# A change to a kernel

A Trainium2 kernel in raw Bass. Each change is traced through the code before it is run; then its result is given, and at the end why.

## The inputs

The reference program's inputs, by name, type and shape:

~~~text
L0_attn_x: float32 [8, 512, 128]
L0_attn_Wg: float32 [128, 128]
L0_attn_bg: float32 [128]
L0_attn_Wi: float32 [128, 128]
L0_attn_bi: float32 [128]
L0_attn_A: float32 [128]
L0_attn_Bp: float32 [128]
L0_attn_Cp: float32 [128]
L0_attn_Dp: float32 [128]
L0_attn_gamma: float32 [128]
L0_attn_beta: float32 [128]
L0_attn_Wfg: float32 [128, 128]
L0_attn_bfg: float32 [128]
L0_attn_Wfu: float32 [128, 128]
L0_attn_bfu: float32 [128]
L0_attn_Wfd: float32 [128, 128]
L0_attn_bfd: float32 [128]
L0_attn_Wo: float32 [128, 128]
L0_attn_bo: float32 [128]
L0_ffn_Wg: float32 [128, 12]
L0_ffn_Wup: float32 [12, 128, 512]
L0_ffn_bup: float32 [12, 512]
L0_ffn_Wdown: float32 [12, 512, 128]
L0_ffn_bdown: float32 [12, 128]
~~~

## The kernel

This version passes the check below. Parts that the changes do not touch are left out, as marked.

~~~python
from contextlib import ExitStack
import concourse.bass as bass
from concourse import mybir
F32 = mybir.dt.float32
BF16 = mybir.dt.bfloat16
F16 = mybir.dt.float16
U32 = mybir.dt.uint32
I32 = mybir.dt.int32
ALU = mybir.AluOpType
ACT = mybir.ActivationFunctionType
AX = mybir.AxisListType
P = 128
D = 128
HID = 512
# ... lines 15 to 17 left out
K = 3
T = 4096
NTT = T // P
NS = NTT // 4
NPH = 4
SEQS = ((0, 1, 2, 3), (4, 5, 6, 7), (0, 1, 2), (3, 4, 5, 6, 7))
AT = tuple(4 * s[0] for s in SEQS)
NT = tuple(4 * len(s) for s in SEQS)
FULL = K * NT[0] + E
NTL = (FULL, K * NTT + E - 1 - FULL) + tuple((K * n * P + E * (P - 1)) // P for n in NT[2:])
NG = tuple((n + 3) // 4 for n in NTL)
TILE0 = tuple(sum(NTL[:n]) for n in range(NPH))
GROUP0 = tuple(sum(NG[:n]) for n in range(NPH))
MT, ML = max(NT), max(NTL)
HS = 3
FRONT = (HS, 3, 2, 3)
GA = tuple(-((E * (P - 1) - (K * (AT[1] * (n == 1) + 4 * f) - FULL * (n == 1)) * P) // P) // 4 for n, f in enumerate(FRONT))
NA = tuple(4 * g for g in GA)
MID = NA[1] + K * (AT[1] + 4) + E - FULL
GM = -((E * (P - 1) - K * NT[0] * P) // P) // 4
NM = 4 * GM
# ... lines 39 to 45 stand in the diff
NW = 3
NXL = 3
NYS = 4
# ... lines 49 to 55 left out
TILES = [(n, k) for n in range(NPH) for k in range(NTL[n])]
GROUPS = [(n, g) for n in range(NPH) for g in range(NG[n])]
NI = len(TILES)
NSC = 8
def size(n, g):
    return min(4, NTL[n] - 4 * g)
# ... lines 62 to 117 left out
TABLES_A = [("V", "A0", 0), ("V", "A1", 1), ("V", "A2", 2)]
TABLES_B = [("V", "Z0", 0), ("A", "Z", 1), ("V", "Z1", 1), ("V", "Z2", 2), ("V", "Z2'", 3), ("V", "Z3", 3), ("V", "Y0", 4), ("V", "Y1", 5),
            ("V", "Y2", 6), ("V", "Y3", 7)]
# ... lines 121 to 126 stand in the diff
    def put(engines, i, kind, s, p):
        for x in engines:
# ... lines 129 to 135 left out
    for s in range(NS):
        for engines, kind, at in CHAIN:
            put(engines, TILE0[1] + at[s], kind, s, 1)
# ... lines 139 to 208 left out
def ring():
    used, last = {}, {}
    free, now, n = [0] * 4, -1, 0
    def take(step, count):
        nonlocal n
        for u in range(count):
            b = min(range(4), key=lambda x: (free[x], (x - n) % 4))
            used.setdefault(step, []).append((4 + b, last.get(b)))
            last[b] = (step, u)
            free[b] = emptied(now, step, u) + 1
# ... lines 219 to 224 stand in the diff
            if next_group(i) is not None:
                take(("X", next_group(i), 0), 1)
# ... lines 227 to 229 left out
USED, LAST = ring()
AIR = 6
def pool_dmas():
# ... lines 233 to 244 left out
    for kind, s in POOL:
        n, q = listed(s, 1 if kind == "K" else 0)
# ... lines 247 to 253 stand in the diff
        j["k", x] = len(j)
    return j
NTH = pool_dmas()
BY_PE = ((3, 0, 4), (5, 0, 4), (7, 0, 2))
class Tick:
    def __init__(self, sem):
        self.sem, self.n = sem, 0
    def on(self, i):
        i.then_inc(self.sem, 1)
        self.n += 1
        return self.n
def macaron_kernel(nc, a, out):
    with ExitStack() as ctx:
        def sb(name, shape, dt=F32):
            return ctx.enter_context(nc.sbuf_tensor(name, shape, dt))
        def sem(name):
            return ctx.enter_context(nc.semaphore(name))
        psum = [ctx.enter_context(nc.psum_tensor(f"ps{i}", [P, 512], F32)) for i in range(8)]
# ... lines 272 to 277 left out
        yk = nc.dram_tensor("yk", [K * NT[3] * P, D], F32, kind="Internal").ap()
# ... lines 279 to 282 left out
        X = sb("X", [P, NTT, D])
        XN = sb("XN", [P, NTT, DXW])
# ... lines 285 to 290 left out
        ident = sb("ident", [P, P])
        LT = sb("LT", [P, P], BF16)
        ones = sb("ones", [P, P], BF16)
        ioei, ioe = sb("ioei", [P, EX], I32), sb("ioe", [P, EX])
        capi, cap = sb("capi", [P, EX], I32), sb("cap", [P, EX])
        ioci, ioc = sb("ioci", [P, NTT], I32), sb("ioc", [P, NTT])
# ... lines 297 to 303 stand in the diff
        V, IX, WHO = sb("V", [P, NTT, 8]), sb("IX", [P, NTT, 8], U32), sb("WHO", [P, NTT, K])
        OH16 = sb("OH16", [P, NTT, K, E], BF16)
# ... lines 306 to 326 left out
        gl = sb("gl", [P, 1])
        one = sb("one", [P, EX])
        pad = sb("pad", [P, DXW])
# ... lines 330 to 343 left out
        dV, eV = sb("dV", [P, MT, K]), sb("eV", [P, MT, K])
        sV, rV = sb("sV", [P, MT]), sb("rV", [P, MT])
        WK = sb("WK", [P, NTT, K])
        SX = [None] + [sb(f"SX{n}", [P, K, NT[n]], U32) for n in range(1, NPH)]
        RC = [None, None] + [sb(f"RC{n}", [P, 2, E]) for n in range(2, NPH)]
# ... lines 349 to 357 left out
        EF = [None] + [sb(f"EF{n}", [P, NTL[n]]) for n in range(1, NPH)]
        eB, eD, eW, eR = ([sb(f"{x}{n}", [1, NTL[n]], U32) for n in range(NPH)] for x in ("eB", "eD", "eW", "eR"))
# ... lines 360 to 370 stand in the diff
        TE = [b[:, :].bitcast(F16)[:, 0:4 * K * NA[0]].rearrange("p (t k i) -> p t k i", k=K, i=NA[0])
              for b in tg[0:4] + ag[0:4]]
        s_x = [sem(f"s_x{i}") for i in range(NS)]
        s_wg, s_v, s_bur, s_bor, s_b3, s_wdn, s_bd = (sem(n) for n in (
            "s_wg", "s_v", "s_bur", "s_bor", "s_b3", "s_wdn", "s_bd"))
        s_dv, s_pool = sem("s_dv"), sem("s_pool")
        s_iota, s_id, s_lt, s_cst, s_bp, s_ac, s_but, s_bu, s_wcp = (sem(n) for n in (
            "s_iota", "s_id", "s_lt", "s_cst", "s_bp", "s_ac", "s_but", "s_bu", "s_wcp"))
        s_xn, s_tp, s_te, s_lg, s_m, s_ct, s_sx, s_taba, s_tab, s_dV, s_eV, s_sy, s_ep = (sem(n) for n in (
            "s_xn", "s_tp", "s_te", "s_lg", "s_m", "s_ct", "s_sx", "s_taba", "s_tab", "s_dV", "s_eV", "s_sy", "s_ep"))
        s_l0, s_wc, s_xna, s_xnb, s_xnc, s_m0, s_ct0, s_sl0, s_ck, s_end, s_tab0, s_or, s_os, s_oh, s_ot, s_inv, s_sg = (
            sem(n) for n in ("s_l0", "s_wc", "s_xna", "s_xnb", "s_xnc", "s_m0", "s_ct0", "s_sl0", "s_ck", "s_end", "s_tab0",
                             "s_or", "s_os", "s_oh", "s_ot", "s_inv", "s_sg"))
        s_x1 = [sem(f"s_x1{j}") for j in range(4)]
        s_air = [sem(f"s_air{j}") for j in range(AIR)]
        s_xp0, s_xh0 = sem("s_xp0"), sem("s_xh0")
        s_pad = [None] + [sem(f"s_pad{n}") for n in range(1, NPH)]
        s_wup, s_wt0 = sem("s_wup"), sem("s_wt0")
        s_xl = [sem(f"s_xl{i}") for i in range(NXL)]
        s_xp, s_xh, s_row, s_up, s_h, s_dn, s_Y = (sem(n) for n in (
            "s_xp", "s_xh", "s_row", "s_up", "s_h", "s_dn", "s_Y"))
        s_ys = [sem(f"s_ys{i}") for i in range(NYS)]
        s_cb = [sem(f"s_cb{q}") for q in range(4)]
        s_l1, s_l2, s_n1, s_t1, s_e1, s_g2, s_i2, s_a2, s_c1, s_du, s_c2, s_t3, s_l3, s_n3 = (sem(n) for n in (
            "s_l1", "s_l2", "s_n1", "s_t1", "s_e1", "s_g2", "s_i2", "s_a2", "s_c1", "s_du", "s_c2", "s_t3", "s_l3", "s_n3"))
        s_t4, s_e4, s_g5, s_i5, s_a5, s_u5, s_wp, s_wt, s_wo, s_wb, s_p7, s_X = (sem(n) for n in (
# ... lines 397 to 402 stand in the diff
        def drained(use):
            (kind, s, p), u = use
            r, c = rank(s, p), s + 1
            if kind == "X":
                n, g = GROUPS[s]
                return (s_xh0, single(n, 4 * g + p) + 1) if 4 * g < singles(n) else (s_xh, s - n - 1)
            return {"T": (s_te, r), "L": (s_m, r), "K": (s_sx, s + 2), "KA": (s_ck, 2), "KB": (s_sl0, 2),
                    "IA": (s_sg, 1), "IB": (s_sg, 2), "KC": (s_sl0, 3), "IC": (s_sg, 3), "A1": (s_e1, c), "A2": ((s_a2, c), (s_c1, 2 * c - 1))[u % 2],
                    "A3": (s_n3, c), "A4": (s_e4, c), "A5": ((s_a5, s_u5)[u % 2], c), "A7": (s_X, c), "W0": (s_wt, 1),
                    "W1": (s_wb, 2), "B": (s_bu, 1), "WC": (s_wc, 2)}[kind]
# ... lines 413 to 416 left out
        def through(j):
            return landings(range(max(0, j - AIR + 1), j + 1))
        def landed(m):
            n, g = GROUPS[m]
            if n == 0:
                return landings([NTH["x", k] for k in range(4 * g, 4 * g + size(n, g))])
            return [(s_xl[m % NXL], 16 * sum(size(*GROUPS[x]) for x in range(NG[0], m + 1)
                                             if x % NXL == m % NXL and GROUPS[x][1]))]
# ... lines 425 to 431 left out
        def scattered(n, count):
            return through(NTH["s", n, 4 * K * count - 1])
# ... lines 434 to 437 left out
        def stored(m):
            n, g = GROUPS[m]
            if n < 3:
                return [(s_ys[m % NYS], 16 * sum(len(homes(*GROUPS[x])) * (2 if GROUPS[x][1] == NG[GROUPS[x][0]] - 1 else 1)
                                                 for x in range(m % NYS, m + 1, NYS)))]
            return landings([NTH["k", k] for k in range(4 * g, 4 * g + size(n, g))])
# ... lines 444 to 449 left out
        def _(e):
            pad_at = {}
            def load_x(q):
                e.dma_start(X[:, 4 * q:4 * q + 4, :], xv[:, 4 * q:4 * q + 4, :]).then_inc(s_x[q], 16)
# ... lines 454 to 462 left out
            for q in SEQS[0]:
# ... lines 464 to 467 left out
            e.dma_start(BD[:], a["ffn_bdown"].rearrange("(o e) d -> o (e d)", o=1).to_broadcast([P, E * D])
                        ).then_inc(s_bd, 16)
            e.wait_ge(s_cst, 1)
            for to, signal in ((xna, s_xna), (xnb, s_xnb), (xnc, s_xnc)):
                e.dma_start(to[ZERO:ZERO + 1, :], pad[0:1, 0:D]).then_inc(signal, 16)
            e.dma_start(xna[NF * P:ZERO, :].rearrange("(t p) d -> p t d", p=P),
# ... lines 474 to 479 stand in the diff
                            XN[:, 4 * s:4 * b, 0:D]).then_inc(signal, 16)
            for q in range(HS):
                e.wait_ge(s_xn, q + 1)
                spread_rows(xna, q, q + 1, s_xna)
            def load_rows(m):
                n, g = GROUPS[m]
                e.wait_ge(*tables_of(n, g))
                at = table(e, eR, n, g, ROWS - P)
                if g == 0:
                    for w in scattered(n, FRONT[n]):
# ... lines 490 to 494 left out
                e.wait_ge(s_xp, m - NXL + 1)
                if n == 3 and g >= NXL:
                    e.wait_ge(s_row, g - NXL + 1)
                for j in range(size(n, g)):
                    e.dma_start(xl[m % NXL][:, j, 0:DX[n]], xs[n][bass.ds(at[j], P), :]
                                ).then_inc(s_xl[m % NXL] if g else s_x1[j], 16)
            def pads(n, x):
# ... lines 502 to 508 left out
                for j in (0, 1):
                    e.dma_start(xs[n][bass.ds(pad_at[2 * (x % 2) + j], P), :], pad[:, 0:DX[n]]).then_inc(s_pad[n], 16)
# ... lines 511 to 514 left out
            def store_y(m):
                n, g = GROUPS[m]
                e.wait_ge(s_Y, TILE0[n] + 4 * g + size(n, g))
                for to, at in homes(n, g):
                    e.dma_start(ys[to].rearrange("(j p) d -> p j d", p=P)[:, 4 * at:4 * at + size(n, g), :],
                                Ys[m % NYS][:, 0:size(n, g), :]).then_inc(s_ys[m % NYS], 16)
            def store(g, a=0, b=4):
                e.dma_start(ov[:, 4 * g + a:4 * g + b, :], X[:, 4 * g + a:4 * g + b, :]).then_inc(s_out, 16)
            load_down(4, E)
            for q in SEQS[1]:
                load_x(q)
            for n in vec:
                e.dma_start(vec[n][:], a["attn_" + n].rearrange("(p o) -> p o", o=1)).then_inc(s_v, 16)
# ... lines 528 to 533 stand in the diff
                    spread_rows(xnc, 0, 4, s_xnc)
                if i == 14:
                    e.wait_ge(s_xn, NS)
# ... lines 537 to 546 left out
                m = GROUP0[n] + k // 4
                if n and k % 4 == 0 and k // 4 + 2 < NG[n]:
# ... lines 549 to 551 left out
                if n + 1 < NPH and k in (NTL[n] - 4, NTL[n] - 3):
                    load_rows(GROUP0[n + 1] + k - (NTL[n] - 4))
            def load_y(q):
                src = yk.rearrange("(p t k) d -> p t k d", t=NT[3], k=K)
                e.dma_start(YL[q], src[:, 4 * q:4 * q + 4, :, :]).then_inc(s_fy[q], 16)
# ... lines 557 to 570 stand in the diff
            e.wait_ge(s_fin, 4)
            store(4)
            e.wait_ge(s_fe, 2)
# ... lines 574 to 582 left out
        def _(e):
# ... lines 584 to 603 left out
            def gather_x(k):
# ... lines 605 to 611 left out
                if m >= NXL:
                    e.wait_ge(s_xp, m - NXL + 1)
# ... lines 614 to 619 left out
            def scatter_x(s, p, x):
# ... lines 621 to 627 left out
                e.indirect_dma_start(
                    xs[n], bass.IndirectOffsetOnAxis(SX[n][:, k, t:t + 1], 0), XN[:, AT[n] + t, 0:DX[n]], None).then_inc(s_air[j % AIR], 16)
            def gather_y(n, t, k):
# ... lines 631 to 633 left out
                if k == 0 and (t == 0 or n == 1 and t == 4):
                    done = GROUP0[1] + MID // 4 if n == 1 and t == 0 else GROUP0[n + 1]
                    for m in range(done - NYS, done):
                        for w in stored(m):
# ... lines 638 to 641 left out
                j = NTH["y", n, K * t + k]
                e.wait_ge(*landing(j - AIR))
                e.indirect_dma_start(
                    YG[:, (AT[n] + t) % 16, k, :], None, ys[n][0:(NTL[0] - NM + MID) * P] if n == 1 and t < 4 else ys[n],
# ... lines 646 to 651 stand in the diff
                e.wait_ge(*landing(j - AIR))
                e.indirect_dma_start(
                    yk, bass.IndirectOffsetOnAxis(row[g % NROW][:, k % 4:k % 4 + 1], 0),
                    Ys[(GROUP0[n] + g) % NYS][:, k % 4, :], None,
# ... lines 656 to 661 left out
            for k in range(NTL[0] - AHEAD):
                gather_x(k + AHEAD)
                while done < SCATTERED[k]:
                    scatter_x(SEQS[1][done // (4 * K)], 0, done % (4 * K))
                    done += 1
            while done < K * NT[1]:
                scatter_x(SEQS[1][done // (4 * K)], 0, done % (4 * K))
                done += 1
            for kind, s in POOL:
# ... lines 671 to 673 left out
                else:
                    n, q = listed(s, 0)
                    for t in range(4 * q, 4 * q + 4):
# ... lines 677 to 683 stand in the diff
                scatter_y(x)
        @block.tensor
        def _(e):
            wd_at = {}
            def bank(step, u=0):
                b, before = USED[step][u]
                if before:
                    e.wait_ge(*drained(before))
                return psum[b]
            def turn4(ps, src):
                for j in range(4):
                    i = e.transpose(ps[:, j * P:(j + 1) * P], src[j], ident[:])
                return i
            def side(step):
# ... lines 698 to 700 left out
                if kind == "T":
                    e.wait_ge(*((s_X, c) if p else (s_x[s], 16)))
                    turn4(bank(step), [X[:, 4 * s + j, :] for j in range(4)]).then_inc(s_tp, 1)
                elif kind == "TF":
                    e.wait_ge(s_x[s], 16)
                    turn4(psum[s], [X[:, 4 * s + j, :] for j in range(4)]).then_inc(s_tp, 1)
# ... lines 707 to 710 left out
                elif kind == "B":
                    e.wait_ge(s_bur, 16)
                    e.transpose(bank(step)[:, 0:E * C], bur[:], ident[0:E * C, 0:E * C]).then_inc(s_but, 1)
# ... lines 714 to 720 left out
                elif kind in ("KA", "KB", "KC"):
# ... lines 722 to 728 left out
                    if kind == "KC":
                        e.matmul(ct[:, (t + 1) * E:(t + 2) * E], ones[:], mc[:, :, 4 * FRONT[1] - 1], start=True, stop=True,
                                 skip_group_check=True)
                        e.matmul(ct[:, (t + 2) * E:(t + 3) * E], ones[:], mc[:, :, 3], start=True, stop=True, skip_group_check=True)
                    e.matmul(ct[:, t * E:(t + 1) * E], ones[:], mc[:, :, t - 1], start=True, stop=True,
                             skip_group_check=True).then_inc(s_ct0, 1)
# ... lines 735 to 747 left out
                elif kind == "K":
# ... lines 749 to 754 left out
                    e.matmul(ct[:, 4 * E:5 * E], ones[:], MC[q][:, :, 3], start=True, stop=True,
                             skip_group_check=True).then_inc(s_ct, 1)
# ... lines 757 to 773 left out
                elif kind == "W0":
                    e.wait_ge(s_v, 16 * (len(vec) + len(wat)))
                    e.transpose(bank(step)[:, 0:D], wat["Wfd"][:], ident[:]).then_inc(s_wp, 1)
                elif kind == "W1":
# ... lines 778 to 780 left out
                    e.matmul(wo[0:1, D:2 * D], vec["bfd"][:, 0:1], wat["Wo"][:], start=True, stop=True,
                             skip_group_check=True).then_inc(s_wo, 1)
# ... lines 783 to 793 left out
            def turn_x(m):
                n, g = GROUPS[m]
                ps = bank(("X", m, 0))
                for w in landed(m):
                    e.wait_ge(*w)
                for j in range(size(n, g)):
                    i = e.transpose(ps[:, j * P:(j + 1) * P], xl[m % NXL][:, j, 0:D], ident[:])
                i.then_inc(s_xp, 1)
                e.wait_ge(*tables_of(n, g))
                for j, v in enumerate(table(e, eW, n, g, HID * (E - 1))):
                    wd_at[(m, j)] = v
            def turn_first(n, x):
                m, j = GROUP0[n] + x // 4, x % 4
                ps = bank(("X", m, j))
                e.wait_ge(*(first_landed(n, x)))
                e.transpose(ps[:, 0:P], xl[m % NXL][:, j, 0:D], ident[:]).then_inc(s_xp0 if j < 3 else s_xp, 1)
                if j == 0:
# ... lines 811 to 816 stand in the diff
            def up(i):
                n, k = TILES[i]
                m, j = GROUP0[n] + k // 4, k % 4
# ... lines 820 to 827 left out
            def down(i):
# ... lines 829 to 835 left out
                if u >= 2 and j == 0:
                    e.wait_ge(s_Y, DRAINS[u - 2][-1] + 1)
# ... lines 838 to 853 left out
            for i in range(NI):
# ... lines 855 to 860 left out
                    down(x)
                if next_group(i) is not None:
# ... lines 863 to 871 stand in the diff
                    i = e.matmul(ps.rearrange("p (t d) -> p t d", d=D), ident[:], YL[s - 3][:, a0:b0, k, :],
                                 start=False, stop=(k == K - 1))
                i.then_inc(s_fp, 1)
        @block.scalar
        def _(e):
            b_at, wu_at = {}, {}
            def weights_at(m):
                n, g = GROUPS[m]
# ... lines 880 to 882 left out
            def weight(i):
                n, k = TILES[i]
                if i >= NW:
                    e.wait_ge(s_up, i - NW + 1)
                e.activation(WT[i % NW][:], WU[:, :, bass.ds(wu_at.pop((GROUP0[n] + k // 4, k % 4)), D)], ACT.Copy
                             ).then_inc(s_wt0, 1)
            def side(step):
# ... lines 890 to 892 left out
                ps = [psum[b] for b, _ in USED.get(step, [])]
                if kind == "B":
                    e.wait_ge(s_but, 1)
                    e.activation(BU[:], ps[0][:, 0:E * C], ACT.Copy).then_inc(s_bu, 1)
                elif kind == "TF":
                    e.wait_ge(s_tp, s + 1)
                    e.activation(sT[q][:], psum[s][:], ACT.Copy).then_inc(s_te, 1)
                elif kind == "T":
                    e.wait_ge(s_tp, r)
                    e.activation(sT[q][:], ps[0][:], ACT.Copy).then_inc(s_te, 1)
# ... lines 903 to 910 left out
                elif kind == "N":
                    if p == 0:
                        e.wait_ge(s_l0, 1 if s < HS else 2 if s in SEQS[0] else 3)
# ... lines 914 to 919 left out
                elif kind == "A1":
                    e.wait_ge(s_t1, c)
                    e.activation(sT[q][:], ps[0][:], ACT.Copy).then_inc(s_e1, 1)
                elif kind in ("A2", "A5"):
# ... lines 924 to 927 left out
                    e.activation(ag[q][:], ps[0][:], ACT.Identity, bias=whole[:, 0:1]).then_inc(
                        s_a2 if kind == "A2" else s_a5, 1)
                elif kind == "C2":
                    e.wait_ge(s_c1, 2 * c)
                    e.activation(ag[q][:], tg[q][:], ACT.Copy, scale=cD[:, 0:1]).then_inc(s_du, 1)
# ... lines 933 to 943 left out
                elif kind == "W0":
                    e.wait_ge(s_wp, 1)
                    e.activation(wfdT[:], ps[0][:, 0:D], ACT.Copy).then_inc(s_wt, 1)
                elif kind == "W1":
                    e.wait_ge(s_wo, 1)
                    e.wait_ge(s_wb, 1)
                    e.activation(wfo[:], ps[0][:, 0:D], ACT.Copy, scale=0.5).then_inc(s_wb, 1)
                elif kind == "KA":
                    e.wait_ge(s_sl0, 1)
                    e.activation(CT[:, 0:NF, :].rearrange("p t e -> p (t e)"), ps[0][:, 0:NF * E], ACT.Copy).then_inc(s_ck, 1)
                    e.activation(c3[:], ps[0][:, NF * E:(NF + 1) * E], ACT.Copy).then_inc(s_ck, 1)
                elif kind == "RS":
                    for t in range(NSC):
                        e.wait_ge(s_or, t // 2 + 1)
                        e.activation(PO[:, t, :, :], PO[:, t, :, :], ACT.Copy, scale=tok[:, t:t + 1]).then_inc(s_os, 1)
                elif kind == "GL":
                    e.activation(gl[:], gl[:], ACT.Gelu)
                elif kind == "Z":
                    n = s
                    e.wait_ge(s_dV, n + 1)
                    e.activation(eV[:, 0:NT[n]], dV[:, 0:NT[n]], ACT.Exp).then_inc(s_eV, 1)
                    e.activation(gl[:], gl[:], ACT.Gelu)
            def turn_x(m):
# ... lines 967 to 974 left out
                e.activation(xT[m % 2][:, 0:w], psum[USED[("X", m, 0)][0][0]][:, 0:w], ACT.Copy).then_inc(s_xh, 1)
            def turned_over(m):
                n, g = GROUPS[m]
                e.wait_ge(s_up, TILE0[n] + 4 * g + size(n, g))
            def turn_first(n, x):
# ... lines 980 to 987 left out
                e.activation(xT[m % 2][:, j * P:(j + 1) * P], psum[USED[("X", m, j)][0][0]][:, 0:P], ACT.Copy
                             ).then_inc(s_xh0, 1)
            def gelu(i):
                n, k = TILES[i]
                b = b_at.pop((GROUP0[n] + k // 4, k % 4))
                e.wait_ge(s_up, i + 1)
                if i >= 3:
                    e.wait_ge(s_dn, i - 2)
                for c in range(C):
# ... lines 997 to 1002 stand in the diff
                side(step)
            e.wait_ge(s_bu, 1)
# ... lines 1005 to 1008 left out
            for i in range(NI):
                n, k = TILES[i]
# ... lines 1011 to 1017 left out
                if k < 2 and n:
                    m = GROUP0[n] - 1
                    g, last = NG[n - 1] - 1, size(n - 1, NG[n - 1] - 1) - 1
                    a, b = (0, last) if k == 0 else (last, last + 1)
                    e.wait_ge(s_Y, TILE0[n] - 1 + k)
                    for to, at in homes(n - 1, g):
                        e.dma_start(ys[to].rearrange("(j p) d -> p j d", p=P)[:, 4 * at + a:4 * at + b, :],
                                    Ys[m % NYS][:, a:b, :]).then_inc(s_ys[m % NYS], 16)
                if weights_next(i) is not None:
                    weights_at(weights_next(i))
                if i + NW < NI:
                    weight(i + NW)
                if next_group(i) is not None:
# ... lines 1031 to 1036 stand in the diff
                for k in range(K):
                    for j in range(a0, b0):
                        y = YL[s - 3][:, j, k, :]
                        i = e.activation(y, y, ACT.Copy, scale=WK[:, 4 * s + j, k:k + 1])
                    i.then_inc(s_fs, 1)
            def summed(x):
                s, a0, b0 = BY_PE[x]
                e.wait_ge(s_fp, x + 1)
# ... lines 1045 to 1050 stand in the diff
            summed(1)
            summed(2)
        @block.vector
        def _(e):
# ... lines 1055 to 1113 left out
            def side(step):
                kind, s, p = step
                q, r, c = s % NR, rank(s, p), s + 1
                ps = [psum[b] for b, _ in USED.get(step, [])]
# ... lines 1118 to 1130 left out
                elif kind == "L":
                    lg = ps[0]
                    v, ix = V[:, 4 * s:4 * s + 4, :], IX[:, 4 * s:4 * s + 4, :]
# ... lines 1134 to 1138 left out
                    for j in range(4):
                        i = e.max_index(ix[:, j, :], v[:, j, :], lg[:, j * E:(j + 1) * E])
                    dv.on(i)
                    e.wait_ge(s_dv, dv.n)
                    dv.on(e.tensor_tensor(
                        OH[:, q], ix[:, :, 0:K].rearrange("p t (k o) -> p k t o", o=1).to_broadcast([P, K, 4, E]),
                        ioe[:, 0:E].rearrange("p (a o e) -> p a o e", a=1, o=1).to_broadcast([P, K, 4, E]), ALU.is_equal))
# ... lines 1146 to 1148 left out
                    dv.on(e.tensor_tensor(M[q][:].rearrange("p e t -> p t e"), M01[:], OH[:, q, 2], ALU.add))
                    e.wait_ge(s_dv, dv.n)
# ... lines 1151 to 1157 stand in the diff
                    before = RC[n][:, (x - 1) % 2, :] if x else cap[:, 0:E]
                    e.wait_ge(s_ct, c)
                    dv.on(e.tensor_tensor(
                        SL2[:], ct[:, 0:4 * E].rearrange("p (t e) -> p t e", e=E),
                        before.rearrange("p (o e) -> p o e", o=1).to_broadcast([P, 4, E]), ALU.add))
                    dv.on(e.tensor_tensor(RC[n][:, x % 2, :], ct[:, 4 * E:5 * E], before, ALU.add))
                    e.wait_ge(s_dv, dv.n - 1)
                    dv.on(e.tensor_tensor(
                        tk[:, :, :, :].rearrange("p k t e -> p k (t e)"),
                        OH[:, q].rearrange("p k t e -> p k (t e)"),
                        SL2[:, :, :].rearrange("p t e -> p (t e)").rearrange("p (o n) -> p o n", o=1).to_broadcast(
# ... lines 1169 to 1206 left out
                elif kind == "A7":
                    e.wait_ge(s_p7, c)
                    x4 = X[:, 4 * s:4 * s + 4, :]
                    e.tensor_tensor(x4, x4, ps[0][:, :].rearrange("p (t d) -> p t d", d=D), ALU.add).then_inc(s_X, 1)
                elif kind == "W1":
                    e.wait_ge(s_bor, 16)
                    e.wait_ge(s_wo, 1)
                    e.tensor_tensor(bor[0][:], bor[0][:], ps[0][0:1, D:2 * D], ALU.add).then_inc(s_wb, 1)
# ... lines 1215 to 1439 left out
            def tile_hot(q, a, b):
                e.tensor_tensor(
                    TE[q][:, :, :, 0:b - a].rearrange("p t k i -> p (t k) i"),
                    iotp[:, a:b].rearrange("p (o i) -> p o i", o=1).to_broadcast([P, 4 * K, b - a]),
                    TF[:, 4 * q:4 * q + 4].rearrange("p t k -> p (t k)").rearrange("p (n o) -> p n o", o=1).to_broadcast(
                        [P, 4 * K, b - a]), ALU.is_equal).then_inc(s_ot, 1)
            def row_pair(t):
                e.tensor_tensor(
                    PO[:, t:t + 2, :, :].rearrange("p t k r -> p (t k) r"),
                    iop[:].rearrange("p (o r) -> p o r", o=1).to_broadcast([P, 2 * K, P]),
                    PF[:, t:t + 2].rearrange("p t k -> p (t k)").rearrange("p (n o) -> p n o", o=1).to_broadcast(
                        [P, 2 * K, P]), ALU.is_equal).then_inc(s_or, 1)
# ... lines 1452 to 1462 left out
            def first_table(ends, a, b, then=None):
# ... lines 1464 to 1482 left out
                e.tensor_scalar(eW[0][:, a:b], eip[:, a:b], float(HID), None, ALU.mult).then_inc(s_tab0, 1)
            def first():
                e.wait_ge(s_wcp, 1)
                e.tensor_tensor(wgc[:], wgate[:], psum[USED[("WC", 0, 0)][0][0]][:, 0:E], ALU.subtract).then_inc(s_wc, 1)
# ... lines 1487 to 1798 left out
            def weights(n):
                a, t = AT[n], NT[n]
                e.wait_ge(s_eV, n + 1)
                dv.on(e.tensor_reduce(sV[:, 0:t], eV[:, 0:t], AX.X, ALU.add))
                e.wait_ge(s_dv, dv.n)
                dv.on(e.reciprocal(rV[:, 0:t], sV[:, 0:t]))
                e.wait_ge(s_dv, dv.n)
                dv.on(e.scalar_tensor_tensor(
                    WK[:, a:a + t], eV[:, 0:t], 0.5, rV[:, 0:t].rearrange("p (t o) -> p t o", o=1).to_broadcast([P, t, K]),
                    ALU.mult, ALU.mult))
            def turn_x(m):
                n, g = GROUPS[m]
                k = size(n, g)
                e.wait_ge(*tables_of(n, g))
                for j, v in enumerate(table(e, eD, n, g, D * (E - 1))):
                    bd_at[(m, j)] = v
# ... lines 1815 to 1821 stand in the diff
                    else:
                        for j in range(4):
                            e.wait_ge(*first_landed(n, j))
                    dv.on(e.tensor_tensor(
                        eq[:, 0:k, :], xl[m % NXL][:, 0:k, D + 1:D + K],
                        EF[n][:, 4 * g:4 * g + k].rearrange("p (j o) -> p j o", o=1).to_broadcast([P, k, 2]), ALU.is_equal))
# ... lines 1828 to 1830 left out
                    if g >= NROW:
                        for w in stored(m - NROW):
# ... lines 1833 to 1838 stand in the diff
                j = i - DRAINS[u][0]
                if j == 0:
                    e.wait_ge(s_dn, DRAINS[u][-1] + 1)
                m = GROUP0[n] + k // 4
                if k % 4 == 0 and m >= NYS:
                    for w in stored(m - NYS):
                        e.wait_ge(*w)
                e.tensor_tensor(Ys[m % NYS][:, k % 4, :], YB[u % 2][:, j * D:(j + 1) * D], BD[:, bass.ds(bd_at.pop((m, k % 4)), D)],
                                ALU.add).then_inc(s_Y, 1)
# ... lines 1848 to 1861 left out
            dv.on(e.memset(pad[:], 0.0))
            e.wait_ge(s_dv, dv.n)
# ... lines 1864 to 1869 stand in the diff
            e.tensor_copy(ioc[:], ioci[:])
            e.tensor_copy(iop[:], iopi[:])
            e.tensor_copy(iotp[:], iotpi[:])
# ... lines 1873 to 1879 left out
            for i in range(NI):
# ... lines 1881 to 1886 left out
                if TILES[i] == (3, 1):
                    rows(GROUP0[3])
                elif TILES[i][0] == 3 and next_group(i) is not None:
# ... lines 1890 to 1898 stand in the diff
                            e.wait_ge(s_dv, dv.n - (b - a - 1))
                        i = e.scalar_tensor_tensor(X[:, 4 * s + j, :], y[:, j, k, :], WK[:, 4 * s + j, k:k + 1],
                                                   X[:, 4 * s + j, :], ALU.mult, ALU.add)
                        if k == K - 1 and j == b - 1:
                            i.then_inc(s_fin, 1)
                        else:
                            dv.on(i)
            last(4, 0, 4)
# ... lines 1907 to 1927 left out
~~~

## The check

Each version is built for the chip and then run in the instruction-level simulator with its race detector on. The run must end, and the outputs must be finite and agree with the reference within bounds. A version can fail by a data race, a semaphore race, a deadlock, NaN or inf, wrong values, a read of memory that it has not written, or a refusal by the build. The simulator fills memory that was never written with NaN and refuses most reads of bytes that still belong to an earlier tile. The race detector takes semaphore waits and drains, with what follows from them, as order. Queue order serves between TensorE's matmuls and transposes, except in the row-tile case below; on another engine it does not order a compute instruction's write after an earlier compute instruction's read, whatever the distance. It also counts as data races, when nothing orders them, two engines on one PSUM bank and 32-partition quadrant, reads included; two matmuls from different row tiles of one tiling mode into one bank and quadrant; and two Pool instructions in which different Q7 cores both read or both write the same 16 partitions, the cores being counted from each operand's start partition. A wait on an engine's compute instruction covers its earlier compute instructions. Most reads of SBUF or PSUM bytes last written under another tensor's name are refused, padding included.

## Change 1, to the kernel above

~~~diff
--- before.py
+++ after.py
@@ -39,7 +39,7 @@
 NF, NB = 4 * HS, NT[0] - 4 * HS
 CAP = MT * P + P
 ROWS = E * CAP + P
-DXW = D + 4
+DXW = D + 5
 DX = (D, D, D, DXW)
 YROWS = (NTL[0] * P, (NTL[0] - NM + NTL[1]) * P, NTL[2] * P)
 OUTSIDE = 1.0e5
@@ -121,6 +121,12 @@
 TABLES_AT = {2: (TILE0[1] + 38, TILE0[1] + 44), 3: (TILE0[1] + 87, TILE0[1] + 99)}
 FETCHED = tuple(min(K * NT[2], 12 + k // 2) for k in range(NTL[3]))
 LEFT = (K * (NT[3] - 4) * P + E * (P - 1)) // P
+BACK = 4 * ((LEFT + 3) // 4)
+NBK = NTL[3] - BACK
+NOH = 7
+SHARES_AT = BACK + 3
+OH_AT = {x: SHARES_AT + 1 + (0 if x < 3 else 1 if x < 5 else 2 if x < 7 else min(x - 4, NTL[3] - SHARES_AT - 2)) for x in range(NBK)}
+BACK_AT = {x: BACK + 6 + x // 2 if x < 6 else BACK + 3 + x for x in range(NBK)}
 FINAL_AT = tuple(12 + 2 * t if t < 4 else next(k + 13 for k in range(NTL[3]) if FETCHED[k] >= K * (t + 1)) for t in range(NT[2]))
 def schedule():
     slots = {x: {i: [] for i in range(-1, NI)} for x in "PAVS"}
@@ -219,6 +225,8 @@
             n = b + 1
     for i in range(-1, NI):
         now = i
+        if i == TILE0[3] + BACK + 1:
+            free[3] = 2 * NI
         if i >= 0:
             for n0, j in firsts(i)[0] + firsts(i)[1]:
                 take(("X", GROUP0[n0] + j // 4, j % 4), 1)
@@ -247,7 +255,7 @@
         for x in range(4 * K * q, 4 * K * (q + 1)):
             j["s" if kind == "K" else "y", n, x] = len(j)
     got = 0
-    for x in range(NTL[3]):
+    for x in range(BACK):
         while got < FETCHED[x]:
             j["y", 2, got] = len(j)
             got += 1
@@ -297,7 +305,8 @@
         iotli, iotl = sb("iotli", [P, ML], I32), sb("iotl", [P, ML])
         toki, ytki = sb("toki", [P, NTT], I32), sb("ytki", [P, NT[3]], I32)
         iopi, iop = wfo[:, :].bitcast(I32), sb("iop", [P, P], F16)
-        iotpi, iotp = sb("iotpi", [P, NTL[0]], I32), sb("iotp", [P, NTL[0]], F16)
+        hT = [sb(f"hT{i}", [P, HID]) for i in range(3)]
+        iotpi, iotp = hT[2][:, 0:NTL[0]].bitcast(I32), sb("iotp", [P, NTL[0]], F16)
         tok = sb("tok", [P, NTT])
         st6, mv = sb("st6", [P, NTT, 6]), sb("mv", [P, NTT, 2])
         v1, nr, na, nb = (sb(n, [P, NTT]) for n in ("v1", "nr", "na", "nb"))
@@ -360,11 +369,15 @@
         eP = [None] + [sb(f"eP{n}", [1, E], U32) for n in range(1, NPH)]
         xl = [sb(f"xl{i}", [P, 4, DXW]) for i in range(NXL)]
         xT = [sb(f"xT{i}", [P, 512]) for i in range(2)]
-        hT = [sb(f"hT{i}", [P, HID]) for i in range(3)]
         Ys = [sb(f"Ys{i}", [P, 4, D]) for i in range(NYS)]
         eq, dk = sb("eq", [P, 4, 2]), sb("dk", [P, 4])
         row = [sb(f"row{i}", [P, 4], U32) for i in range(NROW)]
+        share = sb("share", [P, NBK])
         YG = sb("YG", [P, 16, K, D])
+        spare = XN[:, :, :].rearrange("p t d -> p (t d)")
+        at_token, HOT = spare[:, 0:512], [spare[:, 512 * (x + 1):512 * (x + 2)] for x in range(NOH)]
+        eN, eH = (b[:, :, :].rearrange("p t k -> p (t k)")[:, 0:2 * NBK].rearrange("p (t k) -> p t k", k=2) for b in (dV, eV))
+        one3, sum3 = sV[:, 0:NBK], rV[:, 0:NBK]
         WY = WD[:, :, :].rearrange("p e n -> p (e n)").rearrange("p (t k d) -> p t k d", k=K, d=D)
         YL = [YG[:, 12:16]] + [YG[:, 4 * q:4 * q + 4] for q in range(3)] + [WY[:, 0:4]]
         PO = YG[:, :, :, :].rearrange("p t k d -> p (t k d)").bitcast(F16).rearrange("p (t k r) -> p t k r", k=K, r=P)
@@ -397,6 +410,7 @@
             "s_t4", "s_e4", "s_g5", "s_i5", "s_a5", "s_u5", "s_wp", "s_wt", "s_wo", "s_wb", "s_p7", "s_X"))
         s_fin, s_out, s_fs, s_fp, s_fe = (sem(n) for n in ("s_fin", "s_out", "s_fs", "s_fp", "s_fe"))
         s_fy = [sem(f"s_fy{q}") for q in range(5)]
+        s_exp, s_hot, s_back, s_ykz, s_got = (sem(n) for n in ("s_exp", "s_hot", "s_back", "s_ykz", "s_got"))
         xv = a["x"].rearrange("b s d -> (b s) d").rearrange("(t p) d -> p t d", p=P)
         ov = out.rearrange("b s d -> (b s) d").rearrange("(t p) d -> p t d", p=P)
         WDf = WD[:, :, :].rearrange("p e n -> p (e n)")
@@ -474,6 +488,11 @@
                         pad[:, 0:D].rearrange("p (o d) -> p o d", o=1).to_broadcast([P, ZERO // P - NF, D])).then_inc(s_xna, 16)
             for n in range(1, NPH):
                 e.dma_start(xs[n][E * CAP:ROWS, :], pad[:, 0:DX[n]]).then_inc(s_pad[n], 16)
+            def empty_seq7():
+                dst = yk.rearrange("(p t k) d -> p t k d", t=NT[3], k=K)
+                for t in range(NT[3] - 4, NT[3]):
+                    e.dma_start(dst[:, t, :, :], pad[:, 0:D].rearrange("p (o d) -> p o d", o=1).to_broadcast([P, K, D])
+                                ).then_inc(s_ykz, 16)
             def spread_rows(to, s, b, signal):
                 at = 4 * P * s + (1 if s >= 4 else 0)
                 e.dma_start(to[at:at + 4 * P * (b - s), :].rearrange("(t p) d -> p t d", p=P),
@@ -528,6 +547,8 @@
             for n in wat:
                 e.dma_start(wat[n][:], a["attn_" + n]).then_inc(s_v, 16)
             for i, (n, k) in enumerate(TILES):
+                if i == 20:
+                    empty_seq7()
                 if i == 4:
                     e.wait_ge(s_xn, 4)
                     spread_rows(xnb, 0, 4, s_xnb)
@@ -557,14 +578,11 @@
             e.wait_ge(s_fin, 3)
             store(2)
             e.wait_ge(s_cb[3], 2)
-            for w in through(NTH["k", LEFT - 1]):
+            for w in through(NTH["k", BACK - 1]):
                 e.wait_ge(*w)
             for q in range(4):
                 load_y(q)
             e.wait_ge(s_dn, NI)
-            for m in range(len(GROUPS) - NYS, len(GROUPS)):
-                for w in stored(m):
-                    e.wait_ge(*w)
             load_y(4)
             e.wait_ge(s_fe, 1)
             store(3)
@@ -646,6 +664,8 @@
                     bass.IndirectOffsetOnAxis(SY[n][:, t // 4, k, t % 4:t % 4 + 1], 0)).then_inc(s_air[j % AIR], 16)
             def scatter_y(k):
                 n, g = 3, k // 4
+                if k == 0:
+                    e.wait_ge(s_ykz, 64)
                 e.wait_ge(s_Y, TILE0[n] + k + 1)
                 e.wait_ge(s_row, g + 1)
                 j = NTH["k", k]
@@ -677,7 +697,7 @@
                         for k in range(K):
                             gather_y(n, t, k)
             got = 0
-            for x in range(NTL[3]):
+            for x in range(BACK):
                 while got < FETCHED[x]:
                     gather_y(2, got // K, got % K)
                     got += 1
@@ -811,6 +831,17 @@
                     e.wait_ge(*tables_of(n, 0))
                     for y, v in enumerate(table(e, eW, n, x // 4, HID * (E - 1))):
                         wd_at[(m, y)] = v
+            def give_back(x):
+                m, j = GROUP0[3] + (BACK + x) // 4, (BACK + x) % 4
+                if x == 0:
+                    e.wait_ge(*drained(LAST[3]))
+                    e.matmul(psum[7][:], ident[:], X[:, 28:32, :].rearrange("p t d -> p (t d)"), start=True, stop=True)
+                e.wait_ge(s_hot, x + 1)
+                e.wait_ge(s_Y, TILE0[3] + BACK + x + 1)
+                for t in range(4):
+                    i = e.matmul(psum[7][:, t * P:(t + 1) * P], HOT[x % NOH][:, t * P:(t + 1) * P], Ys[m % NYS][:, j, :],
+                                 start=False, stop=True, skip_group_check=True)
+                i.then_inc(s_back, 1)
             def warm(count):
                 for _ in range(count):
                     e.transpose(HB[0][:, 0:P], ident[:], ident[:])
@@ -863,9 +894,17 @@
                     turn_x(next_group(i))
                 for step in SLOTS["P"][i]:
                     side(step)
+                for x in range(NBK):
+                    if i == TILE0[3] + BACK_AT[x]:
+                        give_back(x)
+            for x in range(NBK):
+                if BACK_AT[x] >= NTL[3]:
+                    give_back(x)
             for x, (s, a0, b0) in enumerate(BY_PE):
                 ps = psum[4 + x][:, 0:(b0 - a0) * D]
                 e.wait_ge(*drained(LAST[x]))
+                if s == 7:
+                    e.wait_ge(s_got, 1)
                 e.matmul(ps, ident[:], X[:, 4 * s + a0:4 * s + b0, :].rearrange("p t d -> p (t d)"), start=True, stop=False)
                 for k in range(K):
                     e.wait_ge(s_fs, K * x + k + 1)
@@ -997,6 +1036,15 @@
                     x = e.activation(hT[i % 3][:, c * P:(c + 1) * P], HB[i % 2][:, c * P:(c + 1) * P], ACT.Gelu,
                                      bias=BU[:, bass.ds(b + c, 1)])
                 x.then_inc(s_h, 1)
+            def shares():
+                e.wait_ge(s_eV, NPH)
+                for g in range(BACK // 4, NG[3]):
+                    m, k = GROUP0[3] + g, size(3, g)
+                    for w in landed(m):
+                        e.wait_ge(*w)
+                    i = e.activation(eN[:, 4 * g - BACK:4 * g - BACK + k, :], xl[m % NXL][:, 0:k, D:D + 4:3], ACT.Exp)
+                i.then_inc(s_exp, 1)
+                e.activation(gl[:], gl[:], ACT.Gelu)
             for q in (1, 3):
                 e.dma_start(X[:, 4 * q:4 * q + 4, :], xv[:, 4 * q:4 * q + 4, :]).then_inc(s_x[q], 16)
             for step in SLOTS["A"][-1]:
@@ -1031,6 +1079,8 @@
                     turn_x(next_group(i))
                 for step in SLOTS["A"][i]:
                     side(step)
+                if TILES[i] == (3, SHARES_AT):
+                    shares()
             def weighted(x):
                 s, a0, b0 = BY_PE[x]
                 e.wait_ge(s_fy[s - 3], 16)
@@ -1045,6 +1095,8 @@
                 e.activation(X[:, 4 * s + a0:4 * s + b0, :].rearrange("p t d -> p (t d)"), psum[4 + x][:, 0:(b0 - a0) * D],
                              ACT.Copy).then_inc(s_fe, 1)
             weighted(0)
+            e.wait_ge(s_back, NBK)
+            e.activation(X[:, 28:32, :].rearrange("p t d -> p (t d)"), psum[7][:], ACT.Copy).then_inc(s_got, 1)
             weighted(1)
             summed(0)
             weighted(2)
@@ -1151,7 +1203,13 @@
                     e.tensor_tensor_scan(MC[q][:].rearrange("p e t -> p (e t)"), run4[:].rearrange("p e t -> p (e t)"),
                                          M[q][:].rearrange("p e t -> p (e t)"), 0.0, ALU.mult, ALU.add).then_inc(s_m, 1)
                     if s in SEQS[3]:
-                        e.tensor_copy(XN[:, 4 * s:4 * s + 4, D:D + K], ix[:, :, 0:K])
+                        e.tensor_copy(XN[:, 4 * s:4 * s + 4, D + (s == 7):D + K], ix[:, :, (s == 7):K])
+                    if s == 7:
+                        far = XN[:, 4 * s:4 * s + 4, D:D + 4:3]
+                        dv.on(e.tensor_tensor(far, v[:, :, 1:K], v[:, :, 0:1].to_broadcast([P, 4, 2]), ALU.subtract))
+                        e.wait_ge(s_dv, dv.n)
+                        dv.on(e.tensor_tensor(
+                            far, far, nr[:, 4 * s:4 * s + 4].rearrange("p (t o) -> p t o", o=1).to_broadcast([P, 4, 2]), ALU.mult))
                 elif kind == "K":
                     ct = ps[0]
                     n, x = listed(s, p)
@@ -1815,7 +1873,7 @@
             def rows(m):
                 n, g = GROUPS[m]
                 k = size(n, g)
-                if n == 3:
+                if n == 3 and g < BACK // 4:
                     if g:
                         for w in landed(m):
                             e.wait_ge(*w)
@@ -1833,6 +1891,40 @@
                             e.wait_ge(*w)
                     e.tensor_tensor(row[g % NROW][:, 0:k], dk[:, 0:k], xl[m % NXL][:, 0:k, DXW - 1], ALU.add
                                     ).then_inc(s_row, 1)
+            def tokens_of():
+                for w in scattered(3, len(SEQS[3])):
+                    e.wait_ge(*w)
+                for t in range(4):
+                    i = e.tensor_scalar(at_token[:, t * P:(t + 1) * P], iop[:], float(K * NT[3]), float(K * (NT[3] - 4 + t)),
+                                        ALU.mult, ALU.add)
+                    dv.on(i)
+            def shares():
+                e.wait_ge(s_exp, 1)
+                for g in range(BACK // 4, NG[3]):
+                    m, k, a0 = GROUP0[3] + g, size(3, g), 4 * g - BACK
+                    dv.on(e.tensor_tensor(
+                        eH[:, a0:a0 + k, :], xl[m % NXL][:, 0:k, D + 1:D + K],
+                        EF[3][:, 4 * g:4 * g + k].rearrange("p (j o) -> p j o", o=1).to_broadcast([P, k, 2]), ALU.is_equal))
+                dv.on(e.scalar_tensor_tensor(sum3, eN[:, :, 0], 1.0, eN[:, :, 1], ALU.add, ALU.add))
+                e.wait_ge(s_dv, dv.n)
+                dv.on(e.scalar_tensor_tensor(one3, eH[:, :, 0], -1.0, eH[:, :, 1], ALU.add, ALU.add))
+                e.wait_ge(s_dv, dv.n)
+                dv.on(e.tensor_tensor(eH[:, :, 0], eH[:, :, 0], eN[:, :, 0], ALU.mult))
+                dv.on(e.tensor_tensor(eH[:, :, 1], eH[:, :, 1], eN[:, :, 1], ALU.mult))
+                dv.on(e.reciprocal(sum3, sum3))
+                e.wait_ge(s_dv, dv.n - 1)
+                dv.on(e.tensor_tensor(eH[:, :, 0], eH[:, :, 0], eH[:, :, 1], ALU.add))
+                e.wait_ge(s_dv, dv.n)
+                dv.on(e.tensor_tensor(one3, eH[:, :, 0], one3, ALU.subtract))
+                e.wait_ge(s_dv, dv.n)
+                dv.on(e.scalar_tensor_tensor(share[:], one3, 0.5, sum3, ALU.mult, ALU.mult))
+                e.wait_ge(s_dv, dv.n)
+            def hot(x):
+                m, j = GROUP0[3] + (BACK + x) // 4, (BACK + x) % 4
+                if x >= NOH:
+                    e.wait_ge(s_back, x - NOH + 1)
+                e.tensor_scalar(HOT[x % NOH], at_token, xl[m % NXL][:, j, DXW - 1:DXW], share[:, x:x + 1],
+                                ALU.is_equal, ALU.mult).then_inc(s_hot, 1)
             def bias_down(i):
                 n, k = TILES[i]
                 u = DRAIN_OF[i]
@@ -1864,6 +1956,7 @@
             e.memset(pad[:, DXW - 1:DXW], OUTSIDE).then_inc(s_cst, 1)
             e.wait_ge(s_iota, 1)
             e.tensor_copy(XN[:, AT[3]:AT[3] + NT[3], DXW - 1], ytki[:])
+            e.memset(XN[:, AT[3]:AT[3] + NT[3], D + K:D + K + 1], 0.0)
             e.tensor_copy(ioe[:], ioei[:])
             e.tensor_copy(cap[:], capi[:])
             e.tensor_scalar(capt[:], capi[:, 0:E], 1.0 / P, None, ALU.mult)
@@ -1890,9 +1983,18 @@
                     rows(next_group(i))
                 for step in SLOTS["V"][i]:
                     side(step)
+                if TILES[i] == (3, 40):
+                    tokens_of()
+                if TILES[i] == (3, SHARES_AT + 1):
+                    shares()
+                for x in range(NBK):
+                    if TILES[i] == (3, OH_AT[x]):
+                        hot(x)
             def last(s, a, b):
                 y = YL[s - 3]
                 e.wait_ge(s_fy[s - 3], 16)
+                if s == 7:
+                    e.wait_ge(s_got, 1)
                 for k in range(K):
                     for j in range(a, b):
                         if k:
~~~

### Trace

1. The hunks in diff order.
- `DXW` goes from D+4 to D+5, which touches XN, xl, pad, xs[3].
- New constants BACK, NBK, NOH, SHARES_AT, OH_AT, BACK_AT.
- `ring()` sets `free[3] = 2 * NI`, withdrawing psum[7].
- `pool_dmas` and the Pool loop end at BACK.
- hT is allocated earlier and iotpi aliases hT[2].
- New `share`; HOT and at_token alias XN; eN/eH/one3/sum3 alias dV/eV/sV/rV.
- Five semaphores.
- Sync: `empty_seq7`; final waits shortened.
- Pool: s_ykz wait.
- PE: `give_back`, s_got wait.
- Scalar: `shares`, copy of psum[7] into X.
- Vector: new columns in L, `rows` cut at BACK, `tokens_of`, `shares`, `hot`, a memset, s_got wait.

2. Numbers. E stands on a line left out; the inputs give E=12 (L0_ffn_Wg is [128, 12]). NTL[3] = (60·128+12·127)//128 = 71. LEFT = 59, BACK = 60, NBK = 11, SHARES_AT = 63. OH_AT: x=0..2 at 64, 3..4 at 65, 5..6 at 66, then 67, 68, 69, 70. BACK_AT: 66,66,67,67,68,68,69,70, then 71,72,73, which fall to the loop after NI. Every x has exactly one place on each engine.

3. Columns of XN. For seqs 3 to 6, D..D+2 hold ix, D+3 the memset zero, D+4 ytki. For s=7, `D + (s == 7):D + K` writes D+1, D+2 with ix 1, 2, and `far` (`D:D+4:3`) writes D and D+3. All five are written before the phase-3 scatter, which follows s_sx from a later vector instruction. Is the memset ordered before `far` on D+3? L waits `s_dv` at dv.n after max_index, and that covers earlier vector instructions. The in-place multiply has a wait before it. `rows` reads only D+1:D+K and DXW-1, so the changed column D disturbs nothing.

4. Does `far` hold the right logit difference? It is (v_k − v_0)·nr. The lines that write nr and dV are left out, so that nr is ready and is the softmax scale cannot be confirmed here.

5. Pad rows: zeros, with OUTSIDE at D+4. Exp gives 1, and the share is finite. is_equal against at_token (at most 127·60+57 = 7677) is false, so the hot row is 0.

6. iotpi on hT[2][:, 0:60] keeps the name hT2. The vector copy to iotp is early. gelu(2) writes hT[2] only after s_up of tile 2, whose inputs rest on gathered rows and vector tables made after that copy. The write is ordered by that chain.

7. XN reuse. spare has 32·133 = 4256 columns; HOT[6] ends at 512·8 = 4096. `tokens_of` at k=40 waits `scattered(3, 5)`, that is scatter index 59 = K·20−1, with the preceding AIR slots. Each Pool DMA waits `landing(j - AIR)`, so earlier scatters are covered too. The spread_rows reads of XN precede the phase-0 gathers that read their rows, which stand earlier in the same Pool order; the gathers' waits for them are left out.

8. dV reuse: scalar writes eN over dV, which the scalar's Exp for n=3 read. `e.wait_ge(s_eV, NPH)` waits on that instruction itself. eV, sV, rV: last read in `weights(3)` by the vector. The rows calls between, whose eq → dk chain feeds s_row, should put an s_dv wait after it, though the wait lines are left out.

9. Vector `shares` by hand. sum3 = e1+1+e2, after a wait for the three eH compares. one3 = h0+h1−1 is completed before eH is multiplied in place. `dv.n - 1` after the reciprocal covers both products. Then h0·e1+h1·e2 − one3 gives 1 for the top expert, e1 or e2 for the others. share = that·0.5/sum. The later `dv.n` covers the reciprocal. This matches `weights` (0.5 · e / sum).

10. xl lifetime. Groups 15, 16, 17 occupy the three xl slots and nothing loads after 17. load_rows for g=17 waits `s_row` ≥ 17−3+1 = 15. Now `rows` runs only for g<15, giving exactly 15 increments, so no hang. Scalar waits `landed` for all three before Exp, and the vector gets that through s_exp. Group 17 is issued at sync k=60 and its needs are around k=52, so scalar k=63 is not in a cycle with it.

11. Ys lifetime. Groups 15..17 keep separate slots of four, and no later group exists. bias_down of g=17 waits stored(13), tiles 52..55, below BACK, so each NTH key exists. The removed sync loop asked stored for groups past 14, whose keys no longer exist; its removal matches. `through(NTH["k", 59])` covers all yk scatters. FETCHED reaches 36 at x=48, below 60, so all phase-2 gathers are still issued.

12. yk. empty_seq7 zeroes t=16..19 with four DMAs, s_ykz = 64, from pad after s_cst. Pool waits 64 before scatter 0. Tiles from LEFT on can hold only seq 7 or pads, since the passing load of seqs 3..6 relied on LEFT−1. Unscattered seq-7 entries are therefore zero, not unwritten, and `load_y(4)` adds nothing twice.

13. psum[7]. The first give_back waits `drained(LAST[3])`; the withdrawal at k=61 leaves no later user, and BY_PE uses banks 4..6. The 512-column start=True matmul sets has_written over the bank; the Trainium skill's PSUM page says matmuls without the first flag then add where the bit is set. That is the intended X + sum. The output is [token, d] because HOT is [row, token] stationary and Ys is [row, d]. X[:,28:32] was waited on by PE in the T step of pass 1 (s_X). Scalar reads the bank only at s_back = 11. GpSimd is not involved.

14. hot(7) at k=67 waits s_back 1, from PE k=66, needing s_hot 1 (k=64) and Y of tile 60. hot(10) at k=70 waits 4, from PE k=67, needing Y of tile 63. HOT reuse is thus guarded. give_back(5) at k=68 needs Y of tile 65, three tiles behind; with a four-tile drain and a two-tile lag of down this would stop. DRAINS and the down lag are left out. A lag of at least three is kept throughout, which suits short drain units, but this is not provable here.

15. End. Scalar copies psum[7] to X after s_back, and PE's read of X came before. s_got is then awaited by PE (s=7) and by vector `last`. PE finishes every give_back before the BY_PE loop, so scalar's wait has no cycle with s_fs or s_fp. Scalar's summed(2) touches tiles 28..29 after s_fp.

16. Operands: tensor_scalar takes two fp32 [P,1] SBUF pointers, the same dtype, as the VectorE page requires. Exp reads a strided SBUF view. Space growth is XN 128 + xl 48 + pad 4 + share 44 = 224 bytes, against iotpi's removed 60·4 = 240, before rounding. The total cannot be formed.

17. Weighing: no fault follows from the printed lines. The riskiest access is HOT over XN, closed by `for w in scattered(3, len(SEQS[3]))`. What stays open is the drain timing in step 14, nr in step 4 and rounding in the space sum. The forecast is a pass.

Verdict before the run: it passes the check (chance of passing: 75 in 100).

### Result

The version passed the check. It also gave the right result on a Trainium2 chip.

## Why change 1 passed

A near version failed with a data race:

~~~text
RaceCondition: Single-core race (core 0)
READ(rV) without proper synchronization with prior op WRITE(rV) which is DVE instruction #1687, but this READ is only synchronized with DVE instructions through #1686.
Prior Instruction I-27181 : DVE TensorScalarPtr out=[dt.float32@rV_set:[[20, 128], [1, 11]]] in=[dt.float32@dV_set:[[60, 128], [2, 11]], 1, dt.float32@dV_set+1:[[60, 128], [2, 11]]] op0=AluOpType.add reverse0=False op1=AluOpType.add reverse1=False apply_transpose=False is_tensor_scalar_addr=False is_scalar_tensor_tensor=True is_tensor_tensor_scan=False negate_second_output=False  update:S[s_dv]++1
[cut]
~~~

From that version to this one (the hunks that bear on the fault; 5 others are left out):

~~~diff
--- before.py
+++ after.py
@@ -1904,6 +1907,7 @@
                         EF[3][:, 4 * g:4 * g + k].rearrange("p (j o) -> p j o", o=1).to_broadcast([P, k, 2]), ALU.is_equal))
                 dv.on(e.scalar_tensor_tensor(sum3, eN[:, :, 0], 1.0, eN[:, :, 1], ALU.add, ALU.add))
-                e.wait_ge(s_dv, dv.n - 1)
+                e.wait_ge(s_dv, dv.n)
                 dv.on(e.scalar_tensor_tensor(one3, eH[:, :, 0], -1.0, eH[:, :, 1], ALU.add, ALU.add))
+                e.wait_ge(s_dv, dv.n)
                 dv.on(e.tensor_tensor(eH[:, :, 0], eH[:, :, 0], eN[:, :, 0], ALU.mult))
                 dv.on(e.tensor_tensor(eH[:, :, 1], eH[:, :, 1], eN[:, :, 1], ALU.mult))
~~~

The easiest place to break is the vector `shares()`, a chain on one engine through rV, sV and eV. The deciding rule is the check's: on this engine only semaphore waits and drains order accesses. The Trainium skill's VectorE page also denies that the pipeline drain makes a same-engine read-after-write safe.

In the near version the wait after `sum3` was `e.wait_ge(s_dv, dv.n - 1)`. It covers the last compare but not the `sum3` write, and no later wait stood before `dv.on(e.reciprocal(sum3, sum3))`. The message matches: a write of rV, #1687, the three-term add over 11 columns; the read was synchronized only through #1686. The reader is not named; the reciprocal is the likely one, as the first reader of rV after that write.

The passing version waits for `dv.n` after `sum3`, and again after `one3`. Either wait covers the reciprocal. The second also holds `one3`'s read of eH before the in-place products, which no run shows by itself. Five other hunks between the two versions are not printed, and the message points to none of them. No chip run of the near version is shown; the same page records that one intervening vector op removed the stale read it measured, and three stand here.

The trace in hindsight. The forecast was right. Step 9 decided it, walking the chain in `shares()`, but it never checked the `sum3` write against the reciprocal's read, the edge where the near version failed. It has one false phrase: "sum3 = e1+1+e2, after a wait for the three eH compares". `sum3` follows them with no `s_dv` wait and reads only eN, guarded by `s_exp`; the wait comes after `sum3`, before `one3`. The other counts recompute: 71, 59, 60, 11 (also in the message), 7677, 4256, 4096, 15, 64, and 224 against 240 bytes. Steps 4, 7, 8, 10 and 14 rest partly on left-out lines or a guess. The result settles step 4's `nr`, step 14's lag and step 16's space.

To carry over. When a chain of small vector operations reuses scratch tensors, match each read and each in-place write to a wait that counts the latest writer or reader of those bytes. A wait for `dv.n - 1` leaves out the instruction just issued.
